# A change to a kernel

A Trainium2 kernel in raw Bass. Each change is traced through the code before it is run; then its result is given, and at the end why.

## The inputs

From the reference program:

~~~python
kernel_name = 'mk_conv_attn_hybrid_d2_conv_nchw128_r4_dfda26'
~~~

The reference program's inputs, by name, type and shape:

~~~text
x: float32 [4, 32, 16, 16]
L0_conv_in_gamma: float32 [32]
L0_conv_in_beta: float32 [32]
L0_conv_wq: float32 [32, 32]
L0_conv_bq: float32 [32]
L0_conv_wk: float32 [32, 32]
L0_conv_bk: float32 [32]
L0_conv_wv: float32 [32, 32]
L0_conv_bv: float32 [32]
L0_conv_wo: float32 [32, 32]
L0_conv_bo: float32 [32]
L0_conv_w_cbr: float32 [32, 32]
L0_conv_b_cbr: float32 [32]
L0_conv_g_cbr: float32 [32]
L0_conv_be_cbr: float32 [32]
L1_ffn_gate_w: float32 [16, 32]
L1_ffn_gate_b: float32 [16]
L1_ffn_weight1: float32 [16, 33, 128]
L1_ffn_weight2: float32 [16, 129, 32]
~~~

## The kernel

This version passes the check below.

~~~python
from contextlib import ExitStack
import numpy as np
import concourse.bass as bass
from concourse import mybir
F32 = mybir.dt.float32
ALU = mybir.AluOpType
ACT = mybir.ActivationFunctionType
AX = mybir.AxisListType
B, C, N = 4, 32, 256
P = B * C
J = N // P
E, H, K = 16, 128, 8
EP = 32
GE = P // C
NG = E // GE
EPS = 1e-5
TAKEN = -3.0e38
WARM = [14, 0, 8, 6, 2, 2, 6, 12, 4, 2, 4, 6, 0]
VEC = ["in_gamma", "in_beta", "bq", "bk", "bv", "bo", "g_cbr", "be_cbr", "gate_b"]
MAT = ["wv", "woT", "wcT"]
CON = ["ident", "center", "mean", "block", "gateT"]
def hybrid_block(nc, xv, wqk, mats, bcb, cons, masks, w1, w2, rows, out):
    with ExitStack() as ctx:
        def sb(name, shape):
            return ctx.enter_context(nc.sbuf_tensor(name, shape, F32))
        names = """x_in wqk_in wvo_in ident_in cons_in masks_in w1_in w2_in rows_in bcbr_in out_done
            eps_set hdiag_zero qm_zero
            stats agg lnv rstd xcen_ready xn_ready
            prod1_mm prod1_ready vmat0_ready prod2_mm prod2_ready bias1_mm bias1_ready xres_ready
            q_mm k_mm q_ready k_ready v_mm vu_ready vo_ready
            s_mm max_ready exp_ready pt_mm pt_dve pt_act pv_mm pv0_mm rsum_ready
            onu_ready ono_ready u_mm o_mm ustats uagg lnu urstd ucen_ready uaff y_ready
            yc_mm ysq_ready yvar_ready lny yrstd_ready xt_ready g_mm g_ready xc_mm xc_ready
            tc_mm tsq_ready tcs_ready var_mm raw_mm lnt trstd_ready logits_ready
            x2c_ready x2t_mm x2t_ready top_ready negmax_ready gexp_ready taken_ready
            wm_ready grec_ready wt_mm wt_dve wt_act pool_mm rep_ready rept_mm pool_ready h_mm h_ready
            z_mm zsel_ready zsum_ready z_ready f_mm final_dve final_act"""
        s = {n: ctx.enter_context(nc.semaphore(n)) for n in names.split()}
        ps = ctx.enter_context(nc.psum_tensor("ps", [P, 8, 512], F32))
        xvec = sb("xvec", [P, N + len(VEC)])
        xs = xvec[:, 0:N]
        qkv = sb("qkv", [P, 2, P])
        mat = sb("mat", [P, len(MAT), P])
        con = sb("con", [P, len(CON), P])
        v = {n: xvec[:, N + i:N + i + 1] for i, n in enumerate(VEC)}
        m = {n: mat[:, i, :] for i, n in enumerate(MAT)} | {"wqT": qkv[:, 0, :], "wkT": qkv[:, 1, :]}
        c = {n: con[:, i, :] for i, n in enumerate(CON)}
        msk = sb("msk", [P, E * B + GE])
        w1s = sb("w1s", [P, NG, H])
        w2s = sb("w2s", [P, E, C])
        row = sb("row", [E, 4, P])
        bcbr = sb("bcbr", [P, P])
        idle = nc.const_aps.tensor(1.0, [P, 2 * P], mybir.dt.bfloat16)
        eps = sb("eps", [P, 1])
        lnv, lnu, lny, lnt = sb("lnv", [P, 1]), sb("lnu", [P, 1]), sb("lny", [P, J, B]), sb("lnt", [P, N])
        bst, bag = sb("bst", [P, 6]), sb("bag", [P, 2])
        rstd, xcen = sb("rstd", [P, 1]), sb("xcen", [P, N])
        xn = sb("xn", [P, N])
        prod1 = sb("prod1", [P, P])
        vmat = sb("vmat", [P, 2, P])
        bias1 = sb("bias1", [P, 1])
        xres = sb("xres", [P, N])
        qm = sb("qm", [P, B, N])
        k = sb("k", [P, N])
        vt = sb("vt", [P, J, B, 2 * C])
        nmx, rsum = sb("nmx", [P, B, J]), sb("rsum", [P, J, B])
        prob = sb("prob", [P, B, J, N])
        pt = sb("pt", [P, B, J, N])
        rs = sb("rs", [P, J, B])
        on = sb("on", [P, 2, J, P])
        ubst, ubag = sb("ubst", [P, J, 6]), sb("ubag", [P, 2])
        urstd, ucen = sb("urstd", [P, 1]), sb("ucen", [P, J, P])
        uaff = sb("uaff", [P, N])
        y = sb("y", [P, N])
        ysq = sb("ysq", [P, J, B, C])
        yvar, yrstd = sb("yvar", [P, J, B]), sb("yrstd", [P, J, B])
        xt = sb("xt", [P, J, B, C])
        gbd = sb("gbd", [P, P])
        xc = sb("xc", [P, N])
        tsq, tcs = sb("tsq", [P, N]), sb("tcs", [P, N])
        trstd, logit = sb("trstd", [P, N]), sb("logit", [P, N])
        x2c = sb("x2c", [P, N])
        x2t = sb("x2t", [P, J, B, C])
        top, negmax, gsum, grec = sb("top", [P, K]), sb("negmax", [P, 1]), sb("gsum", [P, 1]), sb("grec", [P, 1])
        gexp, taken, wm = sb("gexp", [P, N]), sb("taken", [P, N]), sb("wm", [P, N])
        wt = sb("wt", [P, J, B, EP])
        rep = sb("rep", [P, GE, C])
        pooled = sb("pooled", [P, NG, GE, B])
        hdiag = sb("hdiag", [P, NG, P])
        zsel, zsum = sb("zsel", [P, GE, C]), sb("zsum", [P, C])
        zbd = sb("zbd", [P, B, C])
        fin = sb("fin", [P, N])
        def bank(i, n=512, at=0):
            return ps[:, i, at:at + n]
        def img(t, b):
            return t[b * C:(b + 1) * C, :]
        def chunk(t, j):
            return t[:, j * P:(j + 1) * P]
        Q, KK = bank(4, N), bank(5, N)
        PROD1, PROD2, BIAS1 = bank(6, 2 * P), bank(3, P), bank(2, 1)
        V = bank(7).rearrange("p (i k b c) -> p i k b c", i=J, k=2, b=B)
        O = ps[:, 0:J, 0:B * 2 * C].rearrange("p j (b c) -> p j b c", b=B)
        U, OO = ps[:, 2:2 + J, 0:P], bank(4, N)
        YC = ps[:, 4:4 + J, 0:P].rearrange("p j (b c) -> p j b c", b=B)
        G, XC, TC = bank(2, P), bank(6, N), bank(7, N)
        T = ps[:, 0:J, 0:P]
        VAR, RAW, X2T = bank(5, N), bank(4, N), bank(6, N)
        WT = ps[:, 5:5 + J, 0:P]
        POOL, REPT, Z = bank(4, C), bank(6, P), bank(7, GE * C)
        HH = [bank(2, E * B // 2), bank(5, E * B // 2)]
        block = ctx.enter_context(nc.Block())
        @block.sync
        def _(sp):
            sp.dma_start(xvec[:, :], xv).then_inc(s["x_in"], 16)
            sp.dma_start(mat[:, :, :], mats).then_inc(s["wvo_in"], 16)
            sp.dma_start(qkv[:, :, :], wqk).then_inc(s["wqk_in"], 16)
            sp.dma_start(con[:, :, :], cons).then_inc(s["cons_in"], 16)
            sp.dma_start(bcbr[:, :], bcb).then_inc(s["bcbr_in"], 16)
            sp.dma_start(row[:, :, :], rows).then_inc(s["rows_in"], 16)
            sp.dma_start(msk[:, :], masks).then_inc(s["masks_in"], 16)
            sp.dma_start(w1s[:, :, :], w1).then_inc(s["w1_in"], 16)
            sp.dma_start(w2s[:, :, :], w2).then_inc(s["w2_in"], 16)
            sp.wait_ge(s["final_dve"], 1)
            sp.dma_start(out[:, 0:P], fin[:, 0:P]).then_inc(s["out_done"], 16)
            sp.wait_ge(s["out_done"], 32)
        @block.gpsimd
        def _(pool):
            nc.gpsimd.memset(eps[:, :], EPS).then_inc(s["eps_set"], 1)
            nc.gpsimd.memset(qm[:, :, :], 0.0).then_inc(s["qm_zero"], 1)
            nc.gpsimd.memset(hdiag[:, :, :], 0.0).then_inc(s["hdiag_zero"], 1)
            pool.wait_ge(s["trstd_ready"], 1)
            pool.wait_ge(s["tcs_ready"], 1)
            nc.gpsimd.tensor_tensor(x2c[:, :], tcs[:, :], trstd[:, :], ALU.mult).then_inc(s["x2c_ready"], 1)
        @block.scalar
        def _(act):
            nc.scalar.preload_act_table_set("natural_log_exp_and_others")
            def rsqrt(dst, var, log, logged, done):
                nc.scalar.activation(log, var, ACT.Ln, bias=eps[:, :]).then_inc(logged, 1)
                act.wait_ge(logged, 1)
                nc.scalar.activation(dst, log, ACT.Exp, scale=-0.5).then_inc(done, 1)
            act.wait_ge(s["eps_set"], 1)
            act.wait_ge(s["agg"], 1)
            rsqrt(rstd[:, :], bag[:, 1:2], lnv[:, :], s["lnv"], s["rstd"])
            act.wait_ge(s["prod1_mm"], 1)
            nc.scalar.copy(prod1[:, :], PROD1[:, 0:P]).then_inc(s["prod1_ready"], 1)
            nc.scalar.copy(vmat[:, 0, :], PROD1[:, P:2 * P]).then_inc(s["vmat0_ready"], 1)
            act.wait_ge(s["k_mm"], 1)
            nc.scalar.activation(k[:, :], KK, ACT.Identity, bias=v["bk"]).then_inc(s["k_ready"], 1)
            act.wait_ge(s["prod2_mm"], 1)
            nc.scalar.copy(vmat[:, 1, :], PROD2).then_inc(s["prod2_ready"], 1)
            act.wait_ge(s["bias1_mm"], 1)
            nc.scalar.activation(bias1[:, :], BIAS1, ACT.Identity, bias=v["bo"]).then_inc(s["bias1_ready"], 1)
            act.wait_ge(s["bias1_ready"], 1)
            nc.scalar.activation(xres[:, :], xs[:, :], ACT.Identity, bias=bias1[:, :]).then_inc(s["xres_ready"], 1)
            for b in range(B):
                act.wait_ge(s["max_ready"], b + 1)
                for j in range(J):
                    nc.scalar.activation(prob[:, b, j, :], bank(b, N, j * N), ACT.Exp, bias=nmx[:, b, j:j + 1],
                                         accum_out=rsum[:, j, b:b + 1]).then_inc(s["exp_ready"], 1)
                if b == 0:
                    act.wait_ge(s["vu_ready"], 1)
                    nc.scalar.copy(vt[:, :, :, 0:C], V[:, :, 0, :, :]).then_inc(s["vo_ready"], 1)
            act.wait_ge(s["pt_mm"], B)
            nc.scalar.copy(pt[:, B - 1, :, :].rearrange("p i n -> p (i n)"), bank(4 + B - 1)).then_inc(s["pt_act"], 1)
            act.wait_ge(s["uagg"], 1)
            rsqrt(urstd[:, :], ubag[:, 1:2], lnu[:, :], s["lnu"], s["urstd"])
            for j in range(J):
                act.wait_ge(s["yc_mm"], j + 1)
                nc.scalar.activation(ysq[:, j, :, :], YC[:, j, :, :], ACT.Square, scale=float(C) ** -0.5)\
                    .then_inc(s["ysq_ready"], 1)
            act.wait_ge(s["yvar_ready"], J)
            rsqrt(yrstd[:, :, :], yvar[:, :, :], lny[:, :, :], s["lny"], s["yrstd_ready"])
            act.wait_ge(s["xc_mm"], 1)
            nc.scalar.copy(xc[:, :], XC).then_inc(s["xc_ready"], 1)
            act.wait_ge(s["tc_mm"], 1)
            nc.scalar.activation(tsq[:, :], TC, ACT.Square).then_inc(s["tsq_ready"], 1)
            act.wait_ge(s["var_mm"], 1)
            rsqrt(trstd[:, :], VAR, lnt[:, :], s["lnt"], s["trstd_ready"])
            act.wait_ge(s["negmax_ready"], 1)
            nc.scalar.activation(gexp[:, :], logit[:, :], ACT.Exp, bias=negmax[:, :],
                                 accum_out=gsum[:, :]).then_inc(s["gexp_ready"], 1)
            act.wait_ge(s["x2t_mm"], 1)
            nc.scalar.copy(x2t[:, :, :, :].rearrange("p j b c -> p (j b c)"), X2T).then_inc(s["x2t_ready"], 1)
            act.wait_ge(s["wt_mm"], 2)
            nc.scalar.copy(wt[:, 1, :, :].rearrange("p b e -> p (b e)"), WT[:, 1, :]).then_inc(s["wt_act"], 1)
            nc.scalar.preload_act_table(ACT.Gelu)
            act.wait_ge(s["hdiag_zero"], 1)
            hd = hdiag[:, :, :]
            for half in range(2):
                act.wait_ge(s["h_mm"], half + 1)
                place = bass.AP(hd.tensor, hd.offset + half * (NG // 2) * (P + GE),
                                [list(hd.ap[0]), [P + GE, NG // 2], [1, GE], [EP, B]])
                nc.scalar.activation(place, HH[half].rearrange("p (g e b) -> p g e b", e=GE, b=B),
                                     ACT.Gelu).then_inc(s["h_ready"], 1)
            act.wait_ge(s["f_mm"], 2)
            nc.scalar.copy(fin[:, P:2 * P], T[:, 1, :]).then_inc(s["final_act"], 1)
            act.wait_ge(s["final_act"], 1)
            act.dma_start(out[:, P:2 * P], fin[:, P:2 * P]).then_inc(s["out_done"], 16)
        @block.vector
        def _(dve):
            dve.wait_ge(s["x_in"], 16)
            nc.vector.bn_stats(bst[:, :], xs[:, :]).then_inc(s["stats"], 1)
            dve.wait_ge(s["stats"], 1)
            nc.vector.bn_aggr(bag[:, :], bst[:, :]).then_inc(s["agg"], 1)
            dve.wait_ge(s["agg"], 1)
            nc.vector.tensor_scalar(xcen[:, :], xs[:, :], bag[:, 0:1], v["in_gamma"],
                                    ALU.subtract, ALU.mult).then_inc(s["xcen_ready"], 1)
            dve.wait_ge(s["xcen_ready"], 1)
            dve.wait_ge(s["rstd"], 1)
            nc.vector.tensor_scalar(xn[:, :], xcen[:, :], rstd[:, :], v["in_beta"],
                                    ALU.mult, ALU.add).then_inc(s["xn_ready"], 1)
            dve.wait_ge(s["q_mm"], 1)
            dve.wait_ge(s["qm_zero"], 1)
            for b in range(B):
                nc.vector.tensor_scalar(img(qm[:, b, :], b), img(Q, b), img(v["bq"], b), float(C) ** -0.5,
                                        ALU.add, ALU.mult).then_inc(s["q_ready"], 1)
            def take_max(b):
                dve.wait_ge(s["s_mm"], b + 1)
                nc.vector.tensor_reduce(nmx[:, b, :], bank(b).rearrange("p (j m) -> p j m", j=J),
                                        AX.X, ALU.max, negate=True).then_inc(s["max_ready"], 1)
            def take_pt(b):
                dve.wait_ge(s["pt_mm"], b + 1)
                nc.vector.tensor_copy(pt[:, b, :, :].rearrange("p i n -> p (i n)"), bank(4 + b))\
                    .then_inc(s["pt_dve"], 1)
            take_max(0)
            dve.wait_ge(s["v_mm"], 1)
            dve.wait_ge(s["bcbr_in"], 16)
            nc.vector.tensor_tensor(vt[:, :, :, C:2 * C], V[:, :, 1, :, :],
                                    bcbr[:, :].rearrange("p (b c) -> p b c", b=B).unsqueeze(1)
                                    .to_broadcast([P, J, B, C]), ALU.add).then_inc(s["vu_ready"], 1)
            take_max(1)
            take_max(2)
            take_pt(0)
            take_max(3)
            take_pt(1)
            take_pt(2)
            dve.wait_ge(s["exp_ready"], J * B)
            nc.vector.reciprocal(rs[:, :, :], rsum[:, :, :]).then_inc(s["rsum_ready"], 1)
            dve.wait_ge(s["rsum_ready"], 1)
            def normalise(kind, j):
                return nc.vector.tensor_tensor(on[:, kind, j, :].rearrange("p (b c) -> p b c", b=B),
                                               O[:, j, :, kind * C:(kind + 1) * C],
                                               rs[:, j, :].unsqueeze(2).to_broadcast([P, B, C]), ALU.mult)
            dve.wait_ge(s["pv0_mm"], 1)
            normalise(1, 0).then_inc(s["onu_ready"], 1)
            dve.wait_ge(s["pv_mm"], B)
            normalise(1, 1).then_inc(s["onu_ready"], 1)
            for j in range(J):
                normalise(0, j).then_inc(s["ono_ready"], 1)
            for j in range(J):
                dve.wait_ge(s["u_mm"], j + 1)
                nc.vector.bn_stats(ubst[:, j, :], U[:, j, :]).then_inc(s["ustats"], 1)
            dve.wait_ge(s["ustats"], J)
            nc.vector.bn_aggr(ubag[:, :], ubst[:, :, :].rearrange("p j s -> p (j s)")).then_inc(s["uagg"], 1)
            dve.wait_ge(s["uagg"], 1)
            nc.vector.tensor_scalar(ucen[:, :, :], U, ubag[:, 0:1], v["g_cbr"],
                                    ALU.subtract, ALU.mult).then_inc(s["ucen_ready"], 1)
            dve.wait_ge(s["ucen_ready"], 1)
            dve.wait_ge(s["urstd"], 1)
            nc.vector.tensor_scalar(uaff[:, :], ucen[:, :, :].rearrange("p j n -> p (j n)"), urstd[:, :],
                                    v["be_cbr"], ALU.mult, ALU.add).then_inc(s["uaff"], 1)
            dve.wait_ge(s["uaff"], 1)
            dve.wait_ge(s["o_mm"], 1)
            nc.vector.scalar_tensor_tensor(y[:, :], uaff[:, :], 0.0, OO, ALU.max, ALU.add)\
                .then_inc(s["y_ready"], 1)
            for j in range(J):
                dve.wait_ge(s["ysq_ready"], j + 1)
                nc.vector.tensor_reduce(yvar[:, j, :], ysq[:, j, :, :], AX.X, ALU.add)\
                    .then_inc(s["yvar_ready"], 1)
            dve.wait_ge(s["yrstd_ready"], 1)
            nc.vector.tensor_tensor(xt[:, :, :, :], YC, yrstd[:, :, :].unsqueeze(3).to_broadcast([P, J, B, C]),
                                    ALU.mult).then_inc(s["xt_ready"], 1)
            dve.wait_ge(s["g_mm"], 1)
            dve.wait_ge(s["cons_in"], 16)
            nc.vector.tensor_tensor(gbd[:, :], G, c["block"], ALU.mult).then_inc(s["g_ready"], 1)
            dve.wait_ge(s["tsq_ready"], 1)
            nc.vector.tensor_copy(tcs[:, :], TC).then_inc(s["tcs_ready"], 1)
            dve.wait_ge(s["trstd_ready"], 1)
            dve.wait_ge(s["raw_mm"], 1)
            nc.vector.tensor_tensor(logit[:, :], RAW, trstd[:, :], ALU.mult).then_inc(s["logits_ready"], 1)
            dve.wait_ge(s["logits_ready"], 1)
            nc.vector.max(top[:, :], logit[:, :]).then_inc(s["top_ready"], 1)
            dve.wait_ge(s["top_ready"], 1)
            nc.vector.scalar_tensor_tensor(negmax[:, :], top[:, 0:1], v["gate_b"], v["gate_b"], ALU.add,
                                           ALU.subtract, reverse1=True).then_inc(s["negmax_ready"], 1)
            nc.vector.match_replace(taken[:, :], top[:, :], logit[:, :], TAKEN).then_inc(s["taken_ready"], 1)
            dve.wait_ge(s["taken_ready"], 1)
            dve.wait_ge(s["gexp_ready"], 1)
            nc.vector.scalar_tensor_tensor(wm[:, :], taken[:, :], TAKEN, gexp[:, :],
                                           ALU.is_equal, ALU.mult).then_inc(s["wm_ready"], 1)
            nc.vector.reciprocal(grec[:, :], gsum[:, :]).then_inc(s["grec_ready"], 1)
            dve.wait_ge(s["wt_mm"], 1)
            nc.vector.tensor_copy(wt[:, 0, :, :].rearrange("p b e -> p (b e)"), WT[:, 0, :])\
                .then_inc(s["wt_dve"], 1)
            dve.wait_ge(s["pool_mm"], 1)
            dve.wait_ge(s["grec_ready"], 1)
            nc.vector.tensor_scalar(rep[:, :, :], POOL.unsqueeze(1).to_broadcast([P, GE, C]), grec[:, :], None,
                                    ALU.mult).then_inc(s["rep_ready"], 1)
            dve.wait_ge(s["rept_mm"], 1)
            dve.wait_ge(s["masks_in"], 16)
            nc.vector.tensor_tensor(pooled[:, :, :, :],
                                    REPT.rearrange("p (b e) -> p b e", b=B)[:, :, 0:E]
                                    .rearrange("p b (g e) -> p g e b", g=NG),
                                    msk[:, 0:E * B].rearrange("p (g e b) -> p g e b", g=NG, e=GE),
                                    ALU.mult).then_inc(s["pool_ready"], 1)
            dve.wait_ge(s["z_mm"], 1)
            nc.vector.scalar_tensor_tensor(zsel[:, :, :], Z.rearrange("p (e c) -> p e c", e=GE), grec[:, :],
                                           msk[:, E * B:].unsqueeze(2).to_broadcast([P, GE, C]),
                                           ALU.mult, ALU.mult).then_inc(s["zsel_ready"], 1)
            dve.wait_ge(s["zsel_ready"], 1)
            nc.vector.tensor_reduce(zsum[:, :], zsel[:, :, :].rearrange("p e c -> p c e"), AX.X, ALU.add)\
                .then_inc(s["zsum_ready"], 1)
            dve.wait_ge(s["zsum_ready"], 1)
            nc.vector.tensor_tensor(zbd[:, :, :], zsum[:, :].unsqueeze(1).to_broadcast([P, B, C]),
                                    c["block"].rearrange("p (b c) -> p b c", b=B), ALU.mult)\
                .then_inc(s["z_ready"], 1)
            dve.wait_ge(s["f_mm"], 1)
            nc.vector.tensor_copy(fin[:, 0:P], T[:, 0, :]).then_inc(s["final_dve"], 1)
        @block.tensor
        def _(pe):
            mm = nc.tensor.matmul
            def keep_warm(n, at=3):
                for _ in range(n):
                    mm(bank(at, 2 * P), idle[:, 0:P], idle, start=True, stop=True)
            keep_warm(WARM[0], at=0)
            pe.wait_ge(s["wvo_in"], 16)
            pe.wait_ge(s["x_in"], 16)
            mm(PROD1[:, 0:P], m["woT"], m["wv"], start=True, stop=True)
            mm(PROD1[:, P:2 * P], m["wv"], m["woT"], start=True, stop=True).then_inc(s["prod1_mm"], 1)
            keep_warm(WARM[12], at=0)
            mm(BIAS1, m["woT"], v["bv"], start=True, stop=True).then_inc(s["bias1_mm"], 1)
            pe.wait_ge(s["xn_ready"], 1)
            pe.wait_ge(s["wqk_in"], 16)
            mm(KK, m["wkT"], xn[:, :], start=True, stop=True).then_inc(s["k_mm"], 1)
            mm(Q, m["wqT"], xn[:, :], start=True, stop=True).then_inc(s["q_mm"], 1)
            pe.wait_ge(s["prod1_ready"], 1)
            mm(PROD2, prod1[:, :], m["wcT"], start=True, stop=True).then_inc(s["prod2_mm"], 1)
            pe.wait_ge(s["vmat0_ready"], 1)
            pe.wait_ge(s["prod2_ready"], 1)
            for i in range(J):
                last = mm(V[:, i, :, :, :].rearrange("p k b c -> p (k b c)"), chunk(xn, i),
                          vmat[:, :, :].rearrange("p k c -> p (k c)"), start=True, stop=True)
            last.then_inc(s["v_mm"], 1)
            def scores(b):
                pe.wait_ge(s["q_ready"], b + 1)
                for j in range(J):
                    last = mm(bank(b, N, j * N), chunk(qm[:, b, :], j), k[:, :], start=True, stop=True)
                last.then_inc(s["s_mm"], 1)
            def transposes(b):
                pe.wait_ge(s["exp_ready"], J * (b + 1))
                for j in range(J):
                    for i in range(J):
                        last = nc.tensor.transpose(bank(4 + b, P, i * N + j * P), chunk(prob[:, b, j, :], i),
                                                   c["ident"])
                last.then_inc(s["pt_mm"], 1)
            def attend(b):
                if b < B - 1:
                    pe.wait_ge(s["pt_dve"], b + 1)
                else:
                    pe.wait_ge(s["pt_act"], 1)
                for j in range(J):
                    for i in range(J):
                        last = mm(O[:, j, b, :], chunk(pt[:, b, i, :], j), vt[:, i, b, :],
                                  start=(i == 0), stop=(i == J - 1))
                    if b == B - 1 and j == 0:
                        last.then_inc(s["pv0_mm"], 1)
                last.then_inc(s["pv_mm"], 1)
            pe.wait_ge(s["k_ready"], 1)
            scores(0)
            scores(1)
            pe.wait_ge(s["bias1_ready"], 1)
            scores(2)
            pe.wait_ge(s["cons_in"], 16)
            transposes(0)
            scores(3)
            transposes(1)
            pe.wait_ge(s["vo_ready"], 1)
            attend(0)
            transposes(2)
            attend(1)
            transposes(3)
            pe.wait_ge(s["xres_ready"], 1)
            for j in range(J):
                mm(U[:, j, :], m["wcT"], chunk(xres, j), start=True, stop=False, skip_group_check=True)
            attend(2)
            attend(3)
            for j in range(J):
                mm(chunk(OO, j), c["ident"], chunk(xres, j), start=(j == 0), stop=False, skip_group_check=True)
                pe.wait_ge(s["onu_ready"], j + 1)
                mm(U[:, j, :], on[:, 1, j, :], c["ident"], start=False, stop=True,
                   skip_group_check=True).then_inc(s["u_mm"], 1)
            for j in range(J):
                pe.wait_ge(s["ono_ready"], j + 1)
                last = mm(chunk(OO, j), on[:, 0, j, :], c["ident"], start=False, stop=True,
                          skip_group_check=True)
            last.then_inc(s["o_mm"], 1)
            keep_warm(WARM[2], at=5)
            pe.wait_ge(s["y_ready"], 1)
            for j in range(J):
                mm(YC[:, j, :, :].rearrange("p b c -> p (b c)"), chunk(y, j), c["center"],
                   start=True, stop=True).then_inc(s["yc_mm"], 1)
            mm(TC, c["center"], y[:, :], start=True, stop=False, skip_group_check=True)
            for j in range(J):
                mm(T[:, j, :], c["ident"], chunk(y, j), start=True, stop=False, skip_group_check=True)
            keep_warm(WARM[3])
            pe.wait_ge(s["xt_ready"], 1)
            xtj = [xt[:, j, :, :].rearrange("p b c -> p (b c)") for j in range(J)]
            for j in range(J):
                last = nc.tensor.transpose(chunk(XC, j), xtj[j], c["ident"])
            last.then_inc(s["xc_mm"], 1)
            for j in range(J):
                last = mm(G, xtj[j], xtj[j], start=(j == 0), stop=(j == J - 1))
            last.then_inc(s["g_mm"], 1)
            keep_warm(WARM[4])
            pe.wait_ge(s["g_ready"], 1)
            pe.wait_ge(s["xc_ready"], 1)
            mm(TC, gbd[:, :], xc[:, :], start=False, stop=True, skip_group_check=True).then_inc(s["tc_mm"], 1)
            keep_warm(WARM[5])
            pe.wait_ge(s["tsq_ready"], 1)
            mm(VAR, c["mean"], tsq[:, :], start=True, stop=True).then_inc(s["var_mm"], 1)
            pe.wait_ge(s["tcs_ready"], 1)
            mm(RAW, c["gateT"], tcs[:, :], start=True, stop=True).then_inc(s["raw_mm"], 1)
            for j in range(J):
                mm(T[:, j, :], gbd[:, :], chunk(xc, j), start=False, stop=False, skip_group_check=True)
            pe.wait_ge(s["rows_in"], 16)
            mm(HH[0], row[:, 0, :], row[:, 2, 0:E * B // 2], start=True, stop=False, skip_group_check=True)
            mm(Z, row[:, 3, :], row[:, 1, 0:C].unsqueeze(1).to_broadcast([E, GE, C]), start=True,
               stop=False, skip_group_check=True)
            keep_warm(WARM[6])
            pe.wait_ge(s["x2c_ready"], 1)
            for j in range(J):
                last = nc.tensor.transpose(chunk(X2T, j), chunk(x2c, j), c["ident"])
            last.then_inc(s["x2t_mm"], 1)
            keep_warm(WARM[7])
            pe.wait_ge(s["x2t_ready"], 1)
            pe.wait_ge(s["wm_ready"], 1)
            for j in range(J):
                nc.tensor.transpose(WT[:, j, :], chunk(wm, j), c["ident"]).then_inc(s["wt_mm"], 1)
            keep_warm(WARM[8])
            pe.wait_ge(s["wt_dve"], 1)
            pe.wait_ge(s["wt_act"], 1)
            pe.wait_ge(s["x2t_ready"], 1)
            for b in range(B):
                for j in range(J):
                    last = mm(img(POOL, b), wt[:, j, b, :], x2t[:, j, b, :], start=(j == 0), stop=(j == J - 1))
            last.then_inc(s["pool_mm"], 1)
            mm(HH[1], row[:, 0, :], row[:, 2, E * B // 2:E * B], start=True, stop=False, skip_group_check=True)
            keep_warm(WARM[9])
            pe.wait_ge(s["rep_ready"], 1)
            nc.tensor.transpose(REPT, rep[:, :, :].rearrange("p g c -> p (g c)"), c["ident"])\
                .then_inc(s["rept_mm"], 1)
            keep_warm(WARM[9])
            pe.wait_ge(s["pool_ready"], 1)
            pe.wait_ge(s["w1_in"], 16)
            for g in range(NG):
                half, at = g // (NG // 2), g % (NG // 2) * GE * B
                last = mm(HH[half][:, at:at + GE * B], w1s[:, g, :],
                          pooled[:, g, :, :].rearrange("p e b -> p (e b)"),
                          start=False, stop=True, skip_group_check=True)
                if g % (NG // 2) == NG // 2 - 1:
                    last.then_inc(s["h_mm"], 1)
            keep_warm(WARM[10])
            pe.wait_ge(s["w2_in"], 16)
            for g in range(NG):
                pe.wait_ge(s["h_ready"], g // (NG // 2) + 1)
                last = mm(Z, hdiag[:, g, :], w2s[:, g * GE:(g + 1) * GE, :].rearrange("p e c -> p (e c)"),
                          start=False, stop=(g == NG - 1), skip_group_check=True)
            last.then_inc(s["z_mm"], 1)
            keep_warm(WARM[11])
            pe.wait_ge(s["z_ready"], 1)
            for j in range(J):
                mm(T[:, j, :], zbd[:, :, :].rearrange("p b c -> p (b c)"), chunk(wm, j),
                   start=False, stop=True, skip_group_check=True).then_inc(s["f_mm"], 1)
def kernel(**inputs):
    import concourse.bacc as bacc
    from concourse.bass_utils import run_bass_kernel_spmd
    a = {n: np.asarray(t) for n, t in inputs.items()}
    f = np.float32
    def tiled(t):
        return np.tile(t, B)
    def diagonal(t):
        d = np.zeros((B, C, B, t.shape[1]), f)
        for b in range(B):
            d[b, :, b, :] = t
        return d.reshape(P, -1)
    L = "L0_conv_"
    gate_b = np.zeros(EP, f)
    gate_b[:E] = a["L1_ffn_gate_b"]
    cols = [a[L + n] for n in VEC[:-1]] + [gate_b]
    vecs = np.stack([tiled(t) for t in cols], axis=1)
    gateT = np.zeros((C, EP), f)
    gateT[:, :E] = a["L1_ffn_gate_w"].T
    xv = np.concatenate([a["x"].reshape(P, N), vecs], axis=1)
    wqk = np.stack([diagonal(a[L + "wq"].T), diagonal(a[L + "wk"].T)], axis=1)
    mats = np.stack([diagonal(t) for t in (a[L + "wv"], a[L + "wo"].T, a[L + "w_cbr"].T)], axis=1)
    blk = diagonal(np.ones((C, C), f))
    cons = np.stack([np.eye(P, dtype=f), np.eye(P, dtype=f) - blk / f(C), blk / f(C), blk,
                     diagonal(gateT)], axis=1)
    masks = np.zeros((P, E * B + GE), f)
    masks[:, :E * B] = np.broadcast_to(np.eye(GE, dtype=f)[:, None, None, :, None],
                                     (GE, C, NG, GE, B)).reshape(P, E * B)
    for b in range(B):
        masks[b * EP:b * EP + E, E * B:] = np.tile(np.eye(GE, dtype=f), (NG, 1))
    w1, w2 = a["L1_ffn_weight1"], a["L1_ffn_weight2"]
    w1g = np.ascontiguousarray(w1[:, :C, :].reshape(NG, GE, C, H).transpose(1, 2, 0, 3).reshape(P, NG, H))
    w2g = np.ascontiguousarray(w2[:, :H, :].transpose(1, 0, 2))
    rows = np.zeros((E, 4, P), f)
    rows[:, 0, :] = w1[:, C, :]
    rows[:, 1, :C] = w2[:, H, :]
    rows[:, 2, :E * B] = np.repeat(np.eye(E, dtype=f), B, axis=1)
    for b in range(B):
        rows[:, 3, b * EP:b * EP + E] = np.eye(E, dtype=f)
    arrays = {"xv": xv, "wqk": wqk, "mats": mats,
              "bcb": np.tile(a[L + "b_cbr"], (P, B)), "cons": cons,
              "masks": masks, "w1": w1g, "w2": w2g, "rows": rows}
    nc = bacc.Bacc("TRN2", target_bir_lowering=False, num_devices=1)
    args = [nc.dram_tensor(n, t.shape, F32, kind="ExternalInput").ap() for n, t in arrays.items()]
    args.append(nc.dram_tensor("out", (P, N), F32, kind="ExternalOutput").ap())
    hybrid_block(nc, *args)
    r = run_bass_kernel_spmd(nc, [arrays], core_ids=[0])
    return r.results[0]["out"].reshape(B, C, 16, 16)
~~~

## The check

Each version is built for the chip and then run in the instruction-level simulator with its race detector on. The run must end, and the outputs must be finite and agree with the reference within bounds. A version can fail by a data race, a semaphore race, a deadlock, NaN or inf, wrong values, a read of memory that it has not written, or a refusal by the build. The simulator fills memory that was never written with NaN and refuses most reads of bytes that still belong to an earlier tile.

## Change 1, to the kernel above

~~~diff
--- before.py
+++ after.py
@@ -15,7 +15,7 @@
 NG = E // GE
 EPS = 1e-5
 TAKEN = -3.0e38
-WARM = [14, 0, 8, 6, 2, 2, 6, 12, 4, 2, 4, 6, 0]
+WARM = [14, 0, 6, 4, 0, 0, 6, 12, 4, 2, 1, 6, 0]
 VEC = ["in_gamma", "in_beta", "bq", "bk", "bv", "bo", "g_cbr", "be_cbr", "gate_b"]
 MAT = ["wv", "woT", "wcT"]
 CON = ["ident", "center", "mean", "block", "gateT"]
@@ -29,10 +29,10 @@
             prod1_mm prod1_ready vmat0_ready prod2_mm prod2_ready bias1_mm bias1_ready xres_ready
             q_mm k_mm q_ready k_ready v_mm vu_ready vo_ready
             s_mm max_ready exp_ready pt_mm pt_dve pt_act pv_mm pv0_mm rsum_ready
-            onu_ready ono_ready u_mm o_mm ustats uagg lnu urstd ucen_ready uaff y_ready
+            onu_ready ono_ready u_mm o_mm ustats uagg lnu urstd ucen_ready uaff urelu y_ready
             yc_mm ysq_ready yvar_ready lny yrstd_ready xt_ready g_mm g_ready xc_mm xc_ready
             tc_mm tsq_ready tcs_ready var_mm raw_mm lnt trstd_ready logits_ready
-            x2c_ready x2t_mm x2t_ready top_ready negmax_ready gexp_ready taken_ready
+            x2c_ready x2t_mm x2t_ready top_ready negmax_ready gexp_ready gsum_ready taken_ready
             wm_ready grec_ready wt_mm wt_dve wt_act pool_mm rep_ready rept_mm pool_ready h_mm h_ready
             z_mm zsel_ready zsum_ready z_ready f_mm final_dve final_act"""
         s = {n: ctx.enter_context(nc.semaphore(n)) for n in names.split()}
@@ -51,7 +51,7 @@
         row = sb("row", [E, 4, P])
         bcbr = sb("bcbr", [P, P])
         idle = nc.const_aps.tensor(1.0, [P, 2 * P], mybir.dt.bfloat16)
-        eps = sb("eps", [P, 1])
+        eps = sb("eps", [P, P])
         lnv, lnu, lny, lnt = sb("lnv", [P, 1]), sb("lnu", [P, 1]), sb("lny", [P, J, B]), sb("lnt", [P, N])
         bst, bag = sb("bst", [P, 6]), sb("bag", [P, 2])
         rstd, xcen = sb("rstd", [P, 1]), sb("xcen", [P, N])
@@ -70,7 +70,7 @@
         on = sb("on", [P, 2, J, P])
         ubst, ubag = sb("ubst", [P, J, 6]), sb("ubag", [P, 2])
         urstd, ucen = sb("urstd", [P, 1]), sb("ucen", [P, J, P])
-        uaff = sb("uaff", [P, N])
+        uaff = sb("uaff", [P, J, P])
         y = sb("y", [P, N])
         ysq = sb("ysq", [P, J, B, C])
         yvar, yrstd = sb("yvar", [P, J, B]), sb("yrstd", [P, J, B])
@@ -82,6 +82,7 @@
         x2c = sb("x2c", [P, N])
         x2t = sb("x2t", [P, J, B, C])
         top, negmax, gsum, grec = sb("top", [P, K]), sb("negmax", [P, 1]), sb("gsum", [P, 1]), sb("grec", [P, 1])
+        gcopy = sb("gcopy", [P, N])
         gexp, taken, wm = sb("gexp", [P, N]), sb("taken", [P, N]), sb("wm", [P, N])
         wt = sb("wt", [P, J, B, EP])
         rep = sb("rep", [P, GE, C])
@@ -102,9 +103,9 @@
         O = ps[:, 0:J, 0:B * 2 * C].rearrange("p j (b c) -> p j b c", b=B)
         U, OO = ps[:, 2:2 + J, 0:P], bank(4, N)
         YC = ps[:, 4:4 + J, 0:P].rearrange("p j (b c) -> p j b c", b=B)
-        G, XC, TC = bank(2, P), bank(6, N), bank(7, N)
+        G, XC, TC = bank(2, P), bank(6, N), [bank(7, P), bank(3, P)]
         T = ps[:, 0:J, 0:P]
-        VAR, RAW, X2T = bank(5, N), bank(4, N), bank(6, N)
+        VAR, RAW, X2T = [bank(5, P), bank(2, P)], bank(4, N), bank(6, N)
         WT = ps[:, 5:5 + J, 0:P]
         POOL, REPT, Z = bank(4, C), bank(6, P), bank(7, GE * C)
         HH = [bank(2, E * B // 2), bank(5, E * B // 2)]
@@ -128,14 +129,14 @@
             nc.gpsimd.memset(eps[:, :], EPS).then_inc(s["eps_set"], 1)
             nc.gpsimd.memset(qm[:, :, :], 0.0).then_inc(s["qm_zero"], 1)
             nc.gpsimd.memset(hdiag[:, :, :], 0.0).then_inc(s["hdiag_zero"], 1)
-            pool.wait_ge(s["trstd_ready"], 1)
-            pool.wait_ge(s["tcs_ready"], 1)
+            pool.wait_ge(s["trstd_ready"], J)
+            pool.wait_ge(s["tcs_ready"], J)
             nc.gpsimd.tensor_tensor(x2c[:, :], tcs[:, :], trstd[:, :], ALU.mult).then_inc(s["x2c_ready"], 1)
         @block.scalar
         def _(act):
             nc.scalar.preload_act_table_set("natural_log_exp_and_others")
             def rsqrt(dst, var, log, logged, done):
-                nc.scalar.activation(log, var, ACT.Ln, bias=eps[:, :]).then_inc(logged, 1)
+                nc.scalar.activation(log, var, ACT.Ln, bias=eps[:, 0:1]).then_inc(logged, 1)
                 act.wait_ge(logged, 1)
                 nc.scalar.activation(dst, log, ACT.Exp, scale=-0.5).then_inc(done, 1)
             act.wait_ge(s["eps_set"], 1)
@@ -144,10 +145,10 @@
             act.wait_ge(s["prod1_mm"], 1)
             nc.scalar.copy(prod1[:, :], PROD1[:, 0:P]).then_inc(s["prod1_ready"], 1)
             nc.scalar.copy(vmat[:, 0, :], PROD1[:, P:2 * P]).then_inc(s["vmat0_ready"], 1)
+            act.wait_ge(s["prod2_mm"], 1)
+            nc.scalar.copy(vmat[:, 1, :], PROD2).then_inc(s["prod2_ready"], 1)
             act.wait_ge(s["k_mm"], 1)
             nc.scalar.activation(k[:, :], KK, ACT.Identity, bias=v["bk"]).then_inc(s["k_ready"], 1)
-            act.wait_ge(s["prod2_mm"], 1)
-            nc.scalar.copy(vmat[:, 1, :], PROD2).then_inc(s["prod2_ready"], 1)
             act.wait_ge(s["bias1_mm"], 1)
             nc.scalar.activation(bias1[:, :], BIAS1, ACT.Identity, bias=v["bo"]).then_inc(s["bias1_ready"], 1)
             act.wait_ge(s["bias1_ready"], 1)
@@ -157,30 +158,42 @@
                 for j in range(J):
                     nc.scalar.activation(prob[:, b, j, :], bank(b, N, j * N), ACT.Exp, bias=nmx[:, b, j:j + 1],
                                          accum_out=rsum[:, j, b:b + 1]).then_inc(s["exp_ready"], 1)
-                if b == 0:
+                if b == 0 and j == J - 1:
                     act.wait_ge(s["vu_ready"], 1)
                     nc.scalar.copy(vt[:, :, :, 0:C], V[:, :, 0, :, :]).then_inc(s["vo_ready"], 1)
             act.wait_ge(s["pt_mm"], B)
             nc.scalar.copy(pt[:, B - 1, :, :].rearrange("p i n -> p (i n)"), bank(4 + B - 1)).then_inc(s["pt_act"], 1)
             act.wait_ge(s["uagg"], 1)
             rsqrt(urstd[:, :], ubag[:, 1:2], lnu[:, :], s["lnu"], s["urstd"])
+            act.wait_ge(s["urstd"], 1)
+            act.wait_ge(s["ucen_ready"], 1)
+            nc.scalar.activation(uaff[:, 1, :], ucen[:, 1, :], ACT.Relu, scale=urstd[:, :],
+                                 bias=v["be_cbr"]).then_inc(s["urelu"], 1)
             for j in range(J):
                 act.wait_ge(s["yc_mm"], j + 1)
                 nc.scalar.activation(ysq[:, j, :, :], YC[:, j, :, :], ACT.Square, scale=float(C) ** -0.5)\
                     .then_inc(s["ysq_ready"], 1)
             act.wait_ge(s["yvar_ready"], J)
             rsqrt(yrstd[:, :, :], yvar[:, :, :], lny[:, :, :], s["lny"], s["yrstd_ready"])
-            act.wait_ge(s["xc_mm"], 1)
+            act.wait_ge(s["xc_mm"], J)
             nc.scalar.copy(xc[:, :], XC).then_inc(s["xc_ready"], 1)
             act.wait_ge(s["tc_mm"], 1)
-            nc.scalar.activation(tsq[:, :], TC, ACT.Square).then_inc(s["tsq_ready"], 1)
-            act.wait_ge(s["var_mm"], 1)
-            rsqrt(trstd[:, :], VAR, lnt[:, :], s["lnt"], s["trstd_ready"])
+            nc.scalar.activation(chunk(tsq, 0), TC[0], ACT.Square).then_inc(s["tsq_ready"], 1)
+            act.wait_ge(s["tc_mm"], 2)
+            nc.scalar.activation(chunk(tsq, 1), TC[1], ACT.Square).then_inc(s["tsq_ready"], 1)
+            for j in range(J):
+                act.wait_ge(s["var_mm"], j + 1)
+                nc.scalar.activation(chunk(lnt, j), VAR[j], ACT.Ln).then_inc(s["lnt"], 1)
+            for j in range(J):
+                act.wait_ge(s["lnt"], j + 1)
+                nc.scalar.activation(chunk(trstd, j), chunk(lnt, j), ACT.Exp, scale=-0.5)\
+                    .then_inc(s["trstd_ready"], 1)
             act.wait_ge(s["negmax_ready"], 1)
-            nc.scalar.activation(gexp[:, :], logit[:, :], ACT.Exp, bias=negmax[:, :],
-                                 accum_out=gsum[:, :]).then_inc(s["gexp_ready"], 1)
+            nc.scalar.activation(gexp[:, :], logit[:, :], ACT.Exp, bias=negmax[:, :]).then_inc(s["gexp_ready"], 1)
             act.wait_ge(s["x2t_mm"], 1)
             nc.scalar.copy(x2t[:, :, :, :].rearrange("p j b c -> p (j b c)"), X2T).then_inc(s["x2t_ready"], 1)
+            act.wait_ge(s["gexp_ready"], 1)
+            nc.scalar.activation(gcopy[:, :], gexp[:, :], ACT.Copy, accum_out=gsum[:, :]).then_inc(s["gsum_ready"], 1)
             act.wait_ge(s["wt_mm"], 2)
             nc.scalar.copy(wt[:, 1, :, :].rearrange("p b e -> p (b e)"), WT[:, 1, :]).then_inc(s["wt_act"], 1)
             nc.scalar.preload_act_table(ACT.Gelu)
@@ -257,28 +270,35 @@
                                     ALU.subtract, ALU.mult).then_inc(s["ucen_ready"], 1)
             dve.wait_ge(s["ucen_ready"], 1)
             dve.wait_ge(s["urstd"], 1)
-            nc.vector.tensor_scalar(uaff[:, :], ucen[:, :, :].rearrange("p j n -> p (j n)"), urstd[:, :],
+            nc.vector.tensor_scalar(uaff[:, 0, :], ucen[:, 0, :], urstd[:, :],
                                     v["be_cbr"], ALU.mult, ALU.add).then_inc(s["uaff"], 1)
             dve.wait_ge(s["uaff"], 1)
             dve.wait_ge(s["o_mm"], 1)
-            nc.vector.scalar_tensor_tensor(y[:, :], uaff[:, :], 0.0, OO, ALU.max, ALU.add)\
+            nc.vector.scalar_tensor_tensor(chunk(y, 0), uaff[:, 0, :], 0.0, chunk(OO, 0), ALU.max, ALU.add)\
                 .then_inc(s["y_ready"], 1)
+            dve.wait_ge(s["urelu"], 1)
+            nc.vector.tensor_tensor(chunk(y, 1), uaff[:, 1, :], chunk(OO, 1), ALU.add).then_inc(s["y_ready"], 1)
             for j in range(J):
                 dve.wait_ge(s["ysq_ready"], j + 1)
                 nc.vector.tensor_reduce(yvar[:, j, :], ysq[:, j, :, :], AX.X, ALU.add)\
                     .then_inc(s["yvar_ready"], 1)
             dve.wait_ge(s["yrstd_ready"], 1)
-            nc.vector.tensor_tensor(xt[:, :, :, :], YC, yrstd[:, :, :].unsqueeze(3).to_broadcast([P, J, B, C]),
-                                    ALU.mult).then_inc(s["xt_ready"], 1)
-            dve.wait_ge(s["g_mm"], 1)
+            for j in range(J):
+                nc.vector.tensor_tensor(xt[:, j, :, :], YC[:, j, :, :],
+                                        yrstd[:, j, :].unsqueeze(2).to_broadcast([P, B, C]),
+                                        ALU.mult).then_inc(s["xt_ready"], 1)
+            dve.wait_ge(s["g_mm"], J)
             dve.wait_ge(s["cons_in"], 16)
             nc.vector.tensor_tensor(gbd[:, :], G, c["block"], ALU.mult).then_inc(s["g_ready"], 1)
-            dve.wait_ge(s["tsq_ready"], 1)
-            nc.vector.tensor_copy(tcs[:, :], TC).then_inc(s["tcs_ready"], 1)
-            dve.wait_ge(s["trstd_ready"], 1)
-            dve.wait_ge(s["raw_mm"], 1)
-            nc.vector.tensor_tensor(logit[:, :], RAW, trstd[:, :], ALU.mult).then_inc(s["logits_ready"], 1)
-            dve.wait_ge(s["logits_ready"], 1)
+            for j in range(J):
+                dve.wait_ge(s["tsq_ready"], j + 1)
+                nc.vector.tensor_copy(chunk(tcs, j), TC[j]).then_inc(s["tcs_ready"], 1)
+            dve.wait_ge(s["raw_mm"], J)
+            for j in range(J):
+                dve.wait_ge(s["trstd_ready"], j + 1)
+                nc.vector.tensor_tensor(chunk(logit, j), chunk(RAW, j), chunk(trstd, j), ALU.mult)\
+                    .then_inc(s["logits_ready"], 1)
+            dve.wait_ge(s["logits_ready"], J)
             nc.vector.max(top[:, :], logit[:, :]).then_inc(s["top_ready"], 1)
             dve.wait_ge(s["top_ready"], 1)
             nc.vector.scalar_tensor_tensor(negmax[:, :], top[:, 0:1], v["gate_b"], v["gate_b"], ALU.add,
@@ -288,6 +308,7 @@
             dve.wait_ge(s["gexp_ready"], 1)
             nc.vector.scalar_tensor_tensor(wm[:, :], taken[:, :], TAKEN, gexp[:, :],
                                            ALU.is_equal, ALU.mult).then_inc(s["wm_ready"], 1)
+            dve.wait_ge(s["gsum_ready"], 1)
             nc.vector.reciprocal(grec[:, :], gsum[:, :]).then_inc(s["grec_ready"], 1)
             dve.wait_ge(s["wt_mm"], 1)
             nc.vector.tensor_copy(wt[:, 0, :, :].rearrange("p b e -> p (b e)"), WT[:, 0, :])\
@@ -327,14 +348,14 @@
             pe.wait_ge(s["x_in"], 16)
             mm(PROD1[:, 0:P], m["woT"], m["wv"], start=True, stop=True)
             mm(PROD1[:, P:2 * P], m["wv"], m["woT"], start=True, stop=True).then_inc(s["prod1_mm"], 1)
+            mm(BIAS1, m["woT"], v["bv"], start=True, stop=True).then_inc(s["bias1_mm"], 1)
             keep_warm(WARM[12], at=0)
-            mm(BIAS1, m["woT"], v["bv"], start=True, stop=True).then_inc(s["bias1_mm"], 1)
+            pe.wait_ge(s["prod1_ready"], 1)
+            mm(PROD2, prod1[:, :], m["wcT"], start=True, stop=True).then_inc(s["prod2_mm"], 1)
             pe.wait_ge(s["xn_ready"], 1)
             pe.wait_ge(s["wqk_in"], 16)
             mm(KK, m["wkT"], xn[:, :], start=True, stop=True).then_inc(s["k_mm"], 1)
             mm(Q, m["wqT"], xn[:, :], start=True, stop=True).then_inc(s["q_mm"], 1)
-            pe.wait_ge(s["prod1_ready"], 1)
-            mm(PROD2, prod1[:, :], m["wcT"], start=True, stop=True).then_inc(s["prod2_mm"], 1)
             pe.wait_ge(s["vmat0_ready"], 1)
             pe.wait_ge(s["prod2_ready"], 1)
             for i in range(J):
@@ -395,35 +416,39 @@
                           skip_group_check=True)
             last.then_inc(s["o_mm"], 1)
             keep_warm(WARM[2], at=5)
-            pe.wait_ge(s["y_ready"], 1)
-            for j in range(J):
+            for j in range(J):
+                pe.wait_ge(s["y_ready"], j + 1)
                 mm(YC[:, j, :, :].rearrange("p b c -> p (b c)"), chunk(y, j), c["center"],
                    start=True, stop=True).then_inc(s["yc_mm"], 1)
-            mm(TC, c["center"], y[:, :], start=True, stop=False, skip_group_check=True)
+            for j in range(J):
+                mm(TC[j], c["center"], chunk(y, j), start=True, stop=False, skip_group_check=True)
             for j in range(J):
                 mm(T[:, j, :], c["ident"], chunk(y, j), start=True, stop=False, skip_group_check=True)
-            keep_warm(WARM[3])
-            pe.wait_ge(s["xt_ready"], 1)
-            xtj = [xt[:, j, :, :].rearrange("p b c -> p (b c)") for j in range(J)]
-            for j in range(J):
-                last = nc.tensor.transpose(chunk(XC, j), xtj[j], c["ident"])
-            last.then_inc(s["xc_mm"], 1)
-            for j in range(J):
-                last = mm(G, xtj[j], xtj[j], start=(j == 0), stop=(j == J - 1))
-            last.then_inc(s["g_mm"], 1)
-            keep_warm(WARM[4])
+            keep_warm(WARM[3], at=2)
+            for j in range(J):
+                pe.wait_ge(s["xt_ready"], j + 1)
+                xtj = xt[:, j, :, :].rearrange("p b c -> p (b c)")
+                nc.tensor.transpose(chunk(XC, j), xtj, c["ident"]).then_inc(s["xc_mm"], 1)
+                mm(G, xtj, xtj, start=(j == 0), stop=(j == J - 1)).then_inc(s["g_mm"], 1)
+            mm(VAR[0], c["mean"], eps[:, :], start=True, stop=False, skip_group_check=True)
+            keep_warm(WARM[4], at=4)
             pe.wait_ge(s["g_ready"], 1)
             pe.wait_ge(s["xc_ready"], 1)
-            mm(TC, gbd[:, :], xc[:, :], start=False, stop=True, skip_group_check=True).then_inc(s["tc_mm"], 1)
-            keep_warm(WARM[5])
-            pe.wait_ge(s["tsq_ready"], 1)
-            mm(VAR, c["mean"], tsq[:, :], start=True, stop=True).then_inc(s["var_mm"], 1)
-            pe.wait_ge(s["tcs_ready"], 1)
-            mm(RAW, c["gateT"], tcs[:, :], start=True, stop=True).then_inc(s["raw_mm"], 1)
+            for j in range(J):
+                mm(TC[j], gbd[:, :], chunk(xc, j), start=False, stop=True, skip_group_check=True)\
+                    .then_inc(s["tc_mm"], 1)
+            mm(VAR[1], c["mean"], eps[:, :], start=True, stop=False, skip_group_check=True)
+            keep_warm(WARM[5], at=4)
+            for j in range(J):
+                pe.wait_ge(s["tsq_ready"], j + 1)
+                mm(VAR[j], c["mean"], chunk(tsq, j), start=False, stop=True, skip_group_check=True)\
+                    .then_inc(s["var_mm"], 1)
+            for j in range(J):
+                pe.wait_ge(s["tcs_ready"], j + 1)
+                mm(chunk(RAW, j), c["gateT"], chunk(tcs, j), start=True, stop=True).then_inc(s["raw_mm"], 1)
             for j in range(J):
                 mm(T[:, j, :], gbd[:, :], chunk(xc, j), start=False, stop=False, skip_group_check=True)
             pe.wait_ge(s["rows_in"], 16)
-            mm(HH[0], row[:, 0, :], row[:, 2, 0:E * B // 2], start=True, stop=False, skip_group_check=True)
             mm(Z, row[:, 3, :], row[:, 1, 0:C].unsqueeze(1).to_broadcast([E, GE, C]), start=True,
                stop=False, skip_group_check=True)
             keep_warm(WARM[6])
@@ -431,6 +456,8 @@
             for j in range(J):
                 last = nc.tensor.transpose(chunk(X2T, j), chunk(x2c, j), c["ident"])
             last.then_inc(s["x2t_mm"], 1)
+            pe.wait_ge(s["lnt"], J)
+            mm(HH[0], row[:, 0, :], row[:, 2, 0:E * B // 2], start=True, stop=False, skip_group_check=True)
             keep_warm(WARM[7])
             pe.wait_ge(s["x2t_ready"], 1)
             pe.wait_ge(s["wm_ready"], 1)
~~~

### Trace

**1. The hunks in order.**
- WARM: indices 2, 3, 4, 5 become 6, 4, 0, 0; index 10 becomes 1.
- Semaphores `urelu` and `gsum_ready` are added. `eps` grows to [P, P], `uaff` becomes [P, J, P], `gcopy` [P, N] is new.
- PSUM: `TC` becomes banks 7 and 3. `VAR` becomes banks 5 and 2.
- Pool waits for `trstd_ready` and `tcs_ready` at J = 2.
- ACT: the PROD2 copy goes before the `k` copy; the condition becomes `b == 0 and j == J - 1`; a Relu fills `uaff[:, 1, :]`; `tsq`, `lnt`, `trstd` run in halves; `gsum` comes from a separate Copy.
- DVE: `uaff`, `y`, `xt`, `tcs`, `logit` run in halves; a `gsum_ready` wait is added.
- PE: BIAS1 and PROD2 move earlier; YC, TC, XC, G, VAR and RAW run per half; eps matmuls seed VAR; HH[0] moves behind `lnt`.

**2. Does the new front order deadlock?** PE issues PROD1 and BIAS1, waits `prod1_ready`, issues PROD2, then waits `xn_ready`. ACT needs `agg` for `rstd`, then `prod1_mm`, then `prod2_mm`, then `k_mm`. DVE needs only `rstd` for `xn`. No wait points backward. PROD2 is in bank 3, BIAS1 in bank 2, PROD1 in bank 6. `pe.wait_ge(s["prod2_ready"], 1)` precedes scores(3) in bank 3, and `bias1_ready` precedes scores(2) in bank 2. Nothing open here.

**3. The ACT condition.** After the inner loop j is 1 = J - 1, so the `vo_ready` copy still happens at b = 0.

**4. Relu half.** Is each operand written? `ucen` is covered by `act.wait_ge(s["ucen_ready"], 1)`, `urstd` by its own wait, `be_cbr` by the x_in chain. The Trainium skill's page "ScalarE: Activation LUTs" lists relu among the functions present in every set, so the active table holds it. DVE reads `uaff[:, 1, :]` only after `urelu` reaches 1. Relu followed by an add of OO equals the old max-then-add.

**5. Halved `y` against PE.** DVE now does:
- `scalar_tensor_tensor(chunk(y, 0), uaff[:, 0, :], 0.0, chunk(OO, 0), ...)`, giving `y_ready` = 1;
- wait `urelu`;
- `tensor_tensor(chunk(y, 1), uaff[:, 1, :], chunk(OO, 1), ALU.add)`, giving `y_ready` = 2.

`OO = bank(4, N)`, so chunk 0 is bank 4 columns 0..127 and chunk 1 is bank 4 columns 128..255.
PE does `pe.wait_ge(s["y_ready"], j + 1)` and then `mm(YC[:, j, ...], chunk(y, j), c["center"], start=True, ...)`. `YC = ps[:, 4:4 + J, 0:P]`, so YC[0] is bank 4 columns 0..127 and YC[1] is bank 5.
At j = 0 the value awaited is 1. That value covers only the read of OO chunk 0.

Are the bytes disjoint? Yes: PE writes columns 0..127 and DVE reads 128..255. Are the banks disjoint? No: both are bank 4, all four quadrants.

**6. Does anything order those two?** The next PE wait, `y_ready` at 2, stands behind the YC[0] matmul. The six warming matmuls at bank 5 stand in front of the wait and order nothing. On the DVE side the second op waits for `urelu`, which depends on ACT's `urstd` and `ucen_ready`, not on `yc_mm`. The two accesses are unordered both ways.
ACT adds a second pair: after `yc_mm` = 1 it reads YC[0] in bank 4 for `ysq`, and that too is unordered with DVE's read of OO chunk 1.
The version before waited for one `y_ready` that followed the whole read of OO.
The Trainium skill's page "PSUM — Partial Sum Buffer" says a TensorE write and a VectorE read on one bank and quadrant collide even in disjoint columns, that the hardware does not arbitrate, and that PSUM must be guarded by bank and quadrant. This pair has no such guard.

**7. TC and T seeds.** TC[0] in bank 7 follows `pt_act`; TC[1] in bank 3 follows the read of U[1] by `ucen`, which `y_ready` implies. T in banks 0 and 1 follows `ono_ready` 2. `keep_warm(WARM[3], at=2)` uses bank 2, where U[0] has been read; it leaves TC[1] in bank 3 untouched.

**8. XC and G.** j = 0: transpose to bank 6, G start in bank 2. j = 1: transpose to bank 6, G accumulates. ACT reads XC at `xc_mm` 2 and DVE reads G at `g_mm` 2, both after the last write. DVE may still read YC[1] in bank 5 during trip 0, while PE is in banks 6 and 2.

**9. VAR seeds.** VAR[0] writes bank 5 after `xt_ready` 2, so YC[1] is read. `eps` is [P, P], filled by one memset; the chain `eps_set`, `rstd`, `xn_ready` reaches PE. The mean matrix gives EPS, so Ln without a bias keeps the value. VAR[1] writes bank 2 after `g_ready`, so G is read. Nothing clears the bits of bank 5 or 2 before `start=False`.

**10. TC to trstd.** ACT reads bank 7 at `tc_mm` 1 while PE writes bank 3. DVE copies bank 7 after `tsq_ready` 1, while ACT reads bank 3. ACT's Ln reads bank 5 while PE writes bank 2. RAW in bank 4 is read after `raw_mm` 2. Bank 3 warming (index 6) comes behind `tcs_ready` 2. These halves do lie in separate banks, unlike those of step 5.

**11. Late part.** HH[0] in bank 2 waits for `lnt` 2, so VAR[1] has been read. Z in bank 7 follows `tcs_ready` 2. `gcopy` is fully written; `gsum` is read after `gsum_ready`. `x2t_mm`, which ACT awaits before it, depends on `x2c_ready` and not on `gsum`. No cycle forms.

**12. Weighing.** The values look correct and no deadlock or unwritten read appears. The one fault is step 5: after `y_ready` = 1, PE writes YC[0] in bank 4 with no order against DVE's read of OO chunk 1 in the same bank. The forecast is a race report for a PSUM bank conflict. The remaining doubt is whether the detector works by bank or by byte.

Verdict before the run: it fails with a data race (chance of passing: 12 in 100).

### Result

The version failed with a data race.

~~~text
PsumBankConflict: PSUM bank conflict (core 0): PE WRITE(ps) and the earlier DVE READ(ps) both use PSUM bank 4, partitions 0-31, and nothing orders them: the earlier instruction is DVE instruction #28 and engine PE is only synchronized with DVE instructions through #27.
Prior Instruction I-212 : DVE TensorTensor wait:S[urelu]>=1 out=[dt.float32@y_set+128:[[256, 128], [1, 128]]] in=[dt.float32@uaff_set+128:[[256, 128], [1, 128]], dt.float32@ps_set+2176:[[4096, 128], [1, 128]]] op=AluOpType.add  update:S[y_ready]++1
Current Instruction I-365 :  PE Matmult wait:S[y_ready]>=1 out=[dt.float32@ps_set+2048:[[4096, 128], [1, 128]]] in=[dt.float32@con_set+128:[[640, 128], [1, 128]], dt.float32@y_set:[[256, 128], [1, 128]]] start_tensor_calc=True stop_tensor_calc=True tile_size=(128, 128) tile_position=(0, 0)  update:S[yc_mm]++1
~~~

## Trying a fix

Steps 5 and 6 found it: I-212, DVE's add of `chunk(OO, 1)`, and I-365, PE's `YC[0]`, share bank 4. PE's wait on `y_ready` at 1 covers DVE instruction #27, not #28. `YC` needs banks without `OO`; `XC` then takes bank 4, keeping the halves overlapped.

~~~diff
--- before.py
+++ after.py
@@ -103,6 +103,6 @@
         O = ps[:, 0:J, 0:B * 2 * C].rearrange("p j (b c) -> p j b c", b=B)
         U, OO = ps[:, 2:2 + J, 0:P], bank(4, N)
-        YC = ps[:, 4:4 + J, 0:P].rearrange("p j (b c) -> p j b c", b=B)
-        G, XC, TC = bank(2, P), bank(6, N), [bank(7, P), bank(3, P)]
+        YC = ps[:, 5:5 + J, 0:P].rearrange("p j (b c) -> p j b c", b=B)
+        G, XC, TC = bank(2, P), bank(4, N), [bank(7, P), bank(3, P)]
         T = ps[:, 0:J, 0:P]
         VAR, RAW, X2T = [bank(5, P), bank(2, P)], bank(4, N), bank(6, N)
@@ -432,5 +432,5 @@
                 mm(G, xtj, xtj, start=(j == 0), stop=(j == J - 1)).then_inc(s["g_mm"], 1)
             mm(VAR[0], c["mean"], eps[:, :], start=True, stop=False, skip_group_check=True)
-            keep_warm(WARM[4], at=4)
+            keep_warm(WARM[4], at=6)
             pe.wait_ge(s["g_ready"], 1)
             pe.wait_ge(s["xc_ready"], 1)
~~~

`YC` now lies in banks 5 and 6, so neither PE nor ACT touches bank 4 while DVE finishes `OO`. `XC` enters bank 4 after `y_ready` 2, and `RAW` follows `xc_ready`. `VAR[0]` enters bank 5 after `xt_ready` 2; `X2T` comes later in bank 6. The warming line, now of count 0, no longer names the bank of `XC`. The main risk is a fault in the untested later halves or the separate `gsum` copy. Chance of passing: 87 in 100.

The patched version passed the check.

The run confirms that the patched version, which was not run on a chip, has the order that the check asks for. The patch cures the fault by moving banks, adds no wait and gives up no overlap of the change. The edit to `keep_warm(WARM[4], at=4)` is not proven: its count is 0. `keep_warm(WARM[5], at=4)` is also of count 0 and stands behind `xc_ready`, so it needs no mending.

## Why change 1 failed

The rule is in the message and in the Trainium skill's page "PSUM — Partial Sum Buffer": two engines in one bank and quadrant must be ordered, even at disjoint columns. Before the change a single `y_ready` followed the whole read of `OO`.

On a chip. A run would be harmed if the accesses overlap in time: the page reports an error status and mostly wrong read data (not run for this kernel).

The trace in hindsight. The forecast was right. Steps 5 and 6 decided it, and they hold. The result settles the doubt of step 12: the detector goes by bank and partitions, since the two column ranges do not overlap.

Step 6 also named ACT's `ysq` read of YC[0] against DVE's read of OO chunk 1. The message does not name that pair, but the code leaves it just as unordered. The patched version removes it too, because YC[0] is in bank 5 and OO in bank 4.

To carry over. When one producer's step is split into halves with a counted semaphore, check everything that the first count lets another engine do: if it reads or writes a PSUM bank and quadrant that the second half also accesses, even at other columns, something must order the two accesses.
